# A change to a kernel

A Trainium2 kernel in raw Bass for eight cores. Each change is traced through the code before it is run; then its result is given, and at the end why.

## The inputs

From the reference program:

~~~python
kernel_name = 'mk_decoder_postln_d2_seqx_r8_44b737'
~~~

The reference program's inputs, by name, type and shape, before any split over the cores:

~~~text
x: float32 [32, 64, 256]
ctx_1024: float32 [32, 64, 128]
mask_BxS2_bf1: bool [32, 64]
L0_attn_Wq: float32 [256, 256]
L0_attn_Wk: float32 [16, 256]
L0_attn_Wv: float32 [16, 256]
L0_attn_Wo: float32 [256, 256]
L0_xattn_Wq: float32 [256, 2048]
L0_xattn_Wk: float32 [128, 2048]
L0_xattn_Wv: float32 [128, 2048]
L0_xattn_Wo: float32 [2048, 256]
L0_xattn_gq: float32 [128]
L0_xattn_gk: float32 [128]
L0_ffn_w_gate: int8 [256, 1024]
L0_ffn_w_up: int8 [256, 1024]
L0_ffn_w_down: int8 [1024, 256]
L0_ffn_s_gate: float32 [1024]
L0_ffn_s_up: float32 [1024]
L0_ffn_s_down: float32 [256]
L1_attn_Wq_c: float32 [256, 64]
L1_attn_Wq_up: float32 [64, 2048]
L1_attn_Wk: float32 [256, 128]
L1_attn_Wv: float32 [256, 128]
L1_attn_W_comp: float32 [4096, 128]
L1_attn_q_norm_w: float32 [128]
L1_attn_k_norm_w: float32 [128]
L1_attn_sink: float32 [16]
L1_attn_Wg: float32 [4, 512, 256]
L1_attn_Wo: float32 [1024, 256]
L1_xattn_Wq: float32 [256, 2048]
L1_xattn_Wk: float32 [128, 1024]
L1_xattn_Wv: float32 [128, 1024]
L1_xattn_Wo: float32 [2048, 256]
L1_ffn_wq_gate: int32 [704, 256]
L1_ffn_s_gate: float32 [704]
L1_ffn_wq_up: int32 [704, 256]
L1_ffn_s_up: float32 [704]
L1_ffn_wq_down: int32 [256, 704]
L1_ffn_s_down: float32 [256]
~~~

## The kernel

This version passes the check below. Parts that the changes do not touch are left out, as marked.

~~~python
from contextlib import ExitStack
import concourse.bass as bass
from concourse import mybir
F32 = mybir.dt.float32
BF16 = mybir.dt.bfloat16
F32R = mybir.dt.float32r
I32 = mybir.dt.int32
I8 = mybir.dt.int8
U8 = mybir.dt.uint8
ALU = mybir.AluOpType
ACT = mybir.ActivationFunctionType
AX = mybir.AxisListType
NCORES = 8
P = 128
B, T, D = 32, 64, 256
CB = B // NCORES
CN = CB * T
NT = CN // P
KD = D // P
H, HD = 16, 128
NP = H // 2
NU = H // 4
KV = 8
NB = 4
W1 = T + NB
# ... lines 26 to 31 left out
KEY_BANK = {("kt0", 2): 4, ("kt0", 3): 5, ("kt0", 6): 4, ("kt0", 7): 5}
def step_order():
    both = (0, 1)
    turned0, valued0 = (lambda p: [("vt0", p)] if p < NP else []), (lambda p: [("v0", p, j) for j in both])
    early = [("k0", i) for i in range(8)] + turned0(0) + turned0(1)
    for p in range(NP - 1):
        early += valued0(p) + turned0(p + 2)
    early += [("kt0", 0), ("kt0", 1)] + valued0(NP - 1)
# ... lines 40 to 51 stand in the diff
STEPS, STEP_AT = step_order()
LAST_V1 = {b: max((n for n in STEPS if n[0] == "v1" and STEP_AT[n][1] == b), key=STEPS.index) for b in (0, 1, 7)}
class Order:
    def __init__(self, eng, sem):
        self.eng, self.sem, self.n = eng, sem, 0
    def count(self, ins):
        ins.then_inc(self.sem, 1)
        self.n += 1
        return self.n
    def then(self, ins):
        self.eng.wait_ge(self.sem, self.count(ins))
def build(nc, a, out):
    ctx = ExitStack()
    step_no = {name: n for name, (n, _, _) in STEP_AT.items()}
    with ctx:
        def sb(name, shape, dt=F32):
            return ctx.enter_context(nc.sbuf_tensor(name, shape, dt))
        def sem(name):
            return ctx.enter_context(nc.semaphore(name))
# ... lines 71 to 74 left out
        def view(region, at, *shape):
# ... lines 76 to 78 left out
            v = region[:, at:at + n]
# ... lines 80 to 93 left out
        early = sb("early", [P, 456])
        late = sb("late", [P, 828])
        Y = sb("Y", [P, NT, D])
        VT = sb("VT", [P, 2, 2 * CN])
        Eflat = sb("E", [P, 2 * 8 * W1])
# ... lines 99 to 104 left out
        ones = sb("ones", [P, P])
# ... lines 106 to 117 left out
        cb = sb("cb", [P, 2, 8, NB + 1])
# ... lines 119 to 124 left out
        eps5, eps6, eps6b, minus128 = (eps[:, i:i + 1] for i in range(4))
        ps = ctx.enter_context(nc.psum_tensor("ps", [P, 8, 512], F32))
        XT, a0k_w, a0v_w = view(first, 0, KD, CN), view(first, 512, KD, P), view(first, 768, KD, 16)
        ident, causal, headmask, ctxT = view(early, 0, P), view(early, P, T), view(early, 192, 8), view(early, 200, CN)
        keep, blockmask, cols = view(late, 0, T), view(late, 64, NB), view(late, 68, 40)
        cos1, sin1, turn1 = view(late, 108, T), view(late, 172, T)[0:64], view(late, 236, T)
        sd0, sd1, sinkB = view(late, 300, D), view(late, 556, D), view(late, 812, H)
        HI, LO = view(HLr, 0, 1024), view(HLr, 1024, 1024)
        gq_c, gk_c, gqk_c = cols[:, 0:1], cols[:, 1:2], cols[:, 2:3]
        qw_c, kw_c, qkw_c = cols[:, 3:4], cols[:, 4:5], cols[:, 5:6]
# ... lines 135 to 137 left out
        x1v_w, x1o_w, x1k_w, up_w = view(S1, 0, KV, HD), view(S1, 1024, H, D), view(S1, 5120, KV, HD), view(S1, 6144, NU, 4, P)
        f1_f32, f1_tail = view(S1, 0, 4096), view(S1, 4096, D)
# ... lines 140 to 153 left out
        qcT, keysT, vals = view(S7, 0, CN), view(S7, 256, CB, W1), view(S7, 528, CB, HD)
        l1t1, l1t2, l1k = (view(S7, 1040 + CN * j, CN) for j in range(3))
        rotA, rotB = view(S7, 1808, 2, 2 * CN), view(S7, 2832, 2, 2 * CN)
        keysS = view(S7, 5136, CB, W1)
        x1q_hi = view(S7r, 1040, KD, H * HD)
        ckv, ckt, kwB = view(S7, 3856, HD)[0:16], view(S7, 3984, HD)[0:16], view(S7, 4112, HD)[0:16]
        cq_w, k1_w, v1_w = view(small, 0, KD, 64), view(small, 128, KD, HD), view(small, 384, KD, HD)
        raw0 = view(HL, 0, 1536).bitcast(I32)
# ... lines 162 to 170 left out
        E = Eflat[:].rearrange("p (r g k) -> p r g k", r=2, k=W1)
        ksq = view(S4, 0, 8, 512)
        x_hi, x_lo = (r[:, 0:KD * CN].rearrange("p (k n) -> p k n", k=KD) for r in (HI, LO))
        f1_raw = [f1_f32[:, 1408 * j:1408 * (j + 1)].rearrange("p (k n) -> p k n", n=FF1N) for j in range(2)]
        f1_parts = ((f1g, f1_raw[0], slice(0, P), (slice(None), slice(0, FF1N))),
                    (f1u, f1_raw[1], slice(0, P), (slice(None), slice(0, FF1N))),
                    (f1d, f1_f32[:, 2816:4096].rearrange("p (j n) -> p j n", n=D), slice(0, P), (slice(0, 5), slice(None))),
                    (f1d, f1_tail[0:64], slice(0, 64), (5, slice(None))))
        h_hi, h_lo = (r[:, KD * CN:2 * KD * CN].rearrange("p (k n) -> p k n", k=2) for r in (HI, LO))
        (d_x, d_first, d_early, d_a0, d_a0o, d_xv, d_xq, d_const, d_f0, d_l1, d_l1o, d_up, d_comp, d_x1, d_kw, d_x1q, d_f1, d_ck, d_out) = (
            sem("d_" + n) for n in ("x", "first", "early", "a0", "a0o", "xv", "xq", "const", "f0", "l1", "l1o", "up", "comp", "x1", "kw",
                                    "x1q", "f1", "ck", "out"))
# ... lines 183 to 189 stand in the diff
            sem("a0_" + n) for n in ("w", "qmm", "kmm", "vmm", "q", "k", "vbd", "kbd"))
        k_sq, k_red, k_ln, k_rs, k_norm = (sem("k_" + n) for n in ("sq", "red", "ln", "rs", "norm"))
        q_sq, q_sum, r_ln, r_row, r_T, r_rq = (sem(n) for n in ("q_sq", "q_sum", "r_ln", "r_row", "r_T", "r_rq"))
        rope_done, plain_done, rot_read = sem("rope_done"), sem("plain_done"), sem("rot_read")
        f0_cvt, f1_cvt, f1_hi, f1_int = (sem(n) for n in ("f0_cvt", "f1_cvt", "f1_hi", "f1_int"))
        q1_whi, q1_wlo, q1_xhi, q1_xlo = (sem("q1_" + n) for n in ("whi", "wlo", "xhi", "xlo"))
        g_mm, g_cp = sem("g_mm"), sem("g_cp")
        f_xhi, f_xlo, f_mm, f_silu, f_hid, f_hhi, f_hlo, f_down = (
            [sem(f"f{i}_{n}") for i in range(2)] for n in ("xhi", "xlo", "mm", "silu", "hid", "hhi", "hlo", "down"))
        (l_qcmm, l_qc, l_kmm, l_kcp, l_vmm, l_ckmm, l_cksum, l_ksq, l_ksum, l_kln, l_krs, l_keys, l_v, l_ckss, l_ckln, l_ckrs, l_ckv, l_ckT) = (
            sem("l_" + n) for n in ("qcmm", "qc", "kmm", "kcp", "vmm", "ckmm", "cksum", "ksq", "ksum", "kln", "krs", "keys", "v", "ckss", "ckln",
                                    "ckrs", "ckv", "ckT"))
        class Unit:
            s_done = s_free = z_ready = tanh = exp = cz = cexp = p_ready = t_done = pt_ready = v_done = ot_a = ot_v = o_done = None
        def unit(n, *more):
            U = Unit()
            U.s_done, U.s_free, U.exp, U.p_ready, U.t_done, U.pt_ready, U.o_done = (
                sem(f"{n}_{w}") for w in ("s_done", "s_free", "exp", "p_ready", "t_done", "pt_ready", "o_done"))
            return U, [sem(f"{n}_{w}") for w in more]
        U0, (U0.v_done, U0.ot_v) = unit("sa0", "v_done", "ot_v")
        U1, (U1.z_ready,) = unit("xa0", "z_ready")
# ... lines 211 to 216 left out
        def bank(i, n=512):
            return ps[:, i, 0:n]
        def step_bank(*step):
            return STEP_AT[step][1]
        def wait_copied(eng, *step):
            _, b, use = STEP_AT[step]
            eng.wait_ge(step_free[b], use)
# ... lines 224 to 226 left out
        def _(sp):
# ... lines 228 to 230 left out
            load(early[:], a["early"], d_early)
# ... lines 232 to 239 left out
            load(late[:], a["late"], d_const)
# ... lines 241 to 244 left out
            sp.wait_ge(step_mm, step_no["v0", NP - 1, 1] + 1)
# ... lines 246 to 249 left out
            sp.wait_ge(step_mm, step_no["q0", NP - 1] + 1)
# ... lines 251 to 255 left out
            sp.wait_ge(l_ckv, 1)
            for b in range(CB):
                sp.dma_start(vals[T:W1, b, :], ckv[NB * b:NB * b + NB, :]).then_inc(d_ck, 16)
            sp.wait_ge(step_mm, step_no["v1", NP - 1, 1] + 1)
            raw1 = f1_f32.bitcast(I32)
            load(raw1, a["f1"], d_f1)
            load(f1_tail[0:64].bitcast(I32), a["f1_tail"], d_f1)
# ... lines 263 to 268 left out
        def _(g):
            order = Order(g, g_own)
            g.memset(ones[:], 1.0).then_inc(const_g, 1)
# ... lines 272 to 281 left out
            for b in range(CB):
                g.tensor_tensor(kbd[:, b, :].rearrange("p (h k) -> p h k", k=T),
                                k0T[:, b * T:(b + 1) * T].unsqueeze(1).broadcast_to([P, 8, T]),
                                headmask.unsqueeze(2).broadcast_to([P, 8, T]), ALU.mult).then_inc(a0_kbd, 1)
            for i in range(8):
# ... lines 287 to 289 left out
                g.tensor_tensor(ksq[:, i, :], raw, raw, ALU.mult).then_inc(k_sq, 1)
# ... lines 291 to 295 left out
            for i in range(8):
                t, q = i % 2, i // 2
                raw = kraw[:, t, 4 * q:4 * q + 4, :]
                g.tensor_tensor(raw, raw, krs0[:, t, 4 * q:4 * q + 4].unsqueeze(2).broadcast_to([P, 4, HD]),
                                ALU.mult).then_inc(k_norm, 1)
# ... lines 301 to 304 left out
            for n, (w, src, p, at) in enumerate(f1_parts):
                g.wait_ge(f1_hi, n + 1)
                lo, hi = w[1][(p,) + at], w[0][(p,) + at].bitcast(F32)
# ... lines 308 to 315 left out
            for w in f1g + f1u:
                g.tensor_scalar(w[:, :, FF1N:FF1P], ones[:].rearrange("p (k n) -> p k n", k=KD), 0.0, None, ALU.mult).then_inc(f1_cvt, 1)
        @block.tensor
        def _(pe):
            mm = pe.matmul
            issued = []
            def step(*name):
                n = len(issued)
                assert STEPS[n] == name, (STEPS[n], name)
                issued.append(name)
                _, b, use = STEP_AT[name]
                if use >= 2:
                    pe.wait_ge(step_free[b], use - 1)
                return b
            def transposes(L):
                for t in range(NT):
                    pe.wait_ge(ln_done, NT * (L - 1) + t + 1)
                    for k in range(KD):
                        last = pe.transpose(ps[:, 7, k * CN + t * P:k * CN + (t + 1) * P], X[:, t, k * P:(k + 1) * P], ident)
                last.then_inc(xt_psum, 1)
            def cross_keys0(i):
                t, q = i % 2, i // 2
                b = step("k0", i)
# ... lines 339 to 342 left out
                mm(bank(b), ctxT[:, t * P:(t + 1) * P], xk_w[:, q * 512:(q + 1) * 512], start=True, stop=True).then_inc(step_mm, 1)
            def cross_keysT0(i):
                b = step("kt0", i)
                pe.wait_ge(k_norm, 2 * (i // 2) + 2)
                for l in range(2):
                    for t in range(NT):
                        last = pe.transpose(ps[:, b, l * CN + t * P:l * CN + (t + 1) * P], kraw[:, t, 2 * i + l, :], ident)
                last.then_inc(step_mm, 1)
            def values_turned(vt, slot, kv_w):
                b = step(vt, slot)
                for l in range(2):
                    last = mm(ps[:, b, l * CN:(l + 1) * CN], kv_w[:, 2 * slot + l, :], ctxT, start=True, stop=True, skip_group_check=True)
                last.then_inc(step_mm, 1)
            def values_out(vo, p, half, o_w, slot, shared):
                b = step(vo, p, half)
                wait_copied(pe, "vt" + vo[1], slot)
                for j in range(2):
                    for l in range(2):
                        s = 2 * half + j
                        x = VT[:, slot % 2, (p % 2 if shared else l) * CN + s * T:(p % 2 if shared else l) * CN + (s + 1) * T]
                        last = mm(ps[64 * l:64 * l + 64, b, j * D:(j + 1) * D], x, o_w[:, 2 * p + l, :], start=True, stop=True,
                                  skip_group_check=True)
                last.then_inc(step_mm, 1)
# ... lines 366 to 370 left out
            def values0(p):
                if p % 4 == 0:
                    pe.wait_ge(d_xo[p // 4], 16)
                for half in range(2):
                    values_out("v0", p, half, xo_w, p, False)
                turned0(p + 2)
            def turned1(gr):
                if gr == 0:
                    pe.wait_ge(d_x1, 16)
                values_turned("vt1", gr, x1v_w)
            def values1_pair(p):
                for half in range(2):
                    values_out("v1", p, half, x1o_w, p // 2, True)
            def keys1(i):
                b = step("k1", i)
                for l in range(2):
                    last = mm(ps[:, b, l * CN:(l + 1) * CN], x1k_w[:, 2 * i + l, :], ctxT, start=True, stop=True, skip_group_check=True)
                last.then_inc(step_mm, 1)
            def queries(name, i, w):
                b = step(name, i)
                for l in range(2):
                    h = 2 * i + l
                    for k in range(KD):
                        last = mm(ps[:, b, l * CN:(l + 1) * CN], w[:, k, h * HD:(h + 1) * HD], XT[:, k, :], start=k == 0, stop=k == 1,
                                  skip_group_check=True)
                last.then_inc(step_mm, 1)
# ... lines 397 to 403 left out
            def turned_sums(u):
                wait_copied(pe, "qr", u)
                wait_copied(pe, "qn", u)
                if u == 0:
                    pe.wait_ge(const_g, 7)
                    pe.wait_ge(y_read, 4)
                for i in range(2):
                    for a in range(2):
                        last = mm(ps[32 * a:32 * a + 32, scale_bank(2), 0:CN], picks[:, i, 3 - u:35 - u], SQ1[:, u % 2, i, a, :],
                                  start=u == 0 and i == 0, stop=u == NU - 1 and i == 1, skip_group_check=True)
                last.then_inc(q_sum, 1)
            def query_scales(n):
                m = (P, P, 64)[n]
                pe.wait_ge(r_row, n + 1)
                for t in range(NT):
                    last = pe.transpose(ps[:, scale_bank(n), t * P:t * P + m], rrows[n][0:m, t * P:(t + 1) * P], ident[0:m, 0:m])
                last.then_inc(r_T, 1)
            def score(U, u, b, w, keys, masked=False):
                if masked:
                    mm(bank(b), identb[:], vmaskb[:].rearrange("p q t l k -> p (q t l k)"), start=True, stop=False, skip_group_check=True)
                for q in range(2):
                    for t in range(NT):
                        for l in range(2):
                            h = 4 * u + 2 * q + l
                            for j in range(2):
# ... lines 429 to 431 left out
                                else:
                                    o = ps[64 * j:64 * j + 64, b + q, (t * 2 + l) * W1:(t * 2 + l + 1) * W1]
                                last = mm(o, qT[:, h, s * T:(s + 1) * T], keys(h, s), start=not masked, stop=True, skip_group_check=True)
                last.then_inc(U.s_done, 1)
            def turn_pairs(U, u):
                pe.wait_ge(U.p_ready, u + 1)
                for q in range(2):
                    for t in range(NT):
                        g = (q * NT + t) * 2
                        last = pe.transpose(ps[:, 2 + u % 2, (q * NT + t) * P:(q * NT + t + 1) * P],
                                            E64[:, u % 2, g:g + 2, :].rearrange("p l k -> p (l k)"), ident)
                last.then_inc(U.t_done, 1)
            def weigh_pairs(U, L, u):
# ... lines 445 to 447 left out
                for q in range(2):
                    for t in range(NT):
                        for j in range(2):
                            last = mm(ps[64 * j:64 * j + 64, 6, t * D:(t + 1) * D], PTx[:, u % 2, q, t, j * T:(j + 1) * T],
# ... lines 452 to 455 left out
            for k in range(KD):
                last = mm(ps[:, 2, 0:CN], a0k_w[:, k, :], XT[:, k, :], start=k == 0, stop=k == 1)
            last.then_inc(a0_kmm, 1)
            for b in range(CB):
                for j in range(2):
                    for k in range(KD):
                        last = mm(ps[64 * j:64 * j + 64, 3, b * 32 + 16 * j:b * 32 + 16 * j + 16], XT[:, k, b * T:(b + 1) * T],
                                  a0v_w[:, k, :], start=k == 0, stop=k == 1, skip_group_check=True)
            last.then_inc(a0_vmm, 1)
            def score0(u):
# ... lines 466 to 473 left out
                mm(bank(4 + u % 2), identb[:], causalb[:].rearrange("p h k -> p (h k)"), start=True, stop=False, skip_group_check=True)
                for j in range(2):
                    last = mm(ps[64 * j:64 * j + 64, 4 + u % 2, :], q0T[:, hf, t * P + 64 * j:t * P + 64 * j + 64], kbd[:, 2 * t + j, :],
# ... lines 477 to 481 left out
            for i in range(2):
                for k in range(KD):
                    last = mm(ps[:, 5, i * CN:(i + 1) * CN], a0q_w[:, k, i * P:(i + 1) * P], XT[:, k, :], start=k == 0, stop=k == 1,
# ... lines 485 to 495 left out
            for u in range(4):
                t, hf = divmod(u, 2)
                pe.wait_ge(U0.p_ready, u + 1)
                for m in range(4):
                    last = pe.transpose(ps[:, 3, m * P:(m + 1) * P], e0[:, u % 2, m * P:(m + 1) * P], ident)
# ... lines 501 to 505 left out
                for m in range(4):
                    for j in range(2):
                        last = mm(ps[32 * m:32 * m + 32, 2, j * T:(j + 1) * T], v0bd[:, 2 * t + j, :], PT0[:, m * P + j * T:m * P + (j + 1) * T],
# ... lines 509 to 518 left out
                last = mm(Yp[:, t, :], OT0[:, u % 2, :], a0o_w[:, hf, :], start=u == 0, stop=hf == 1, skip_group_check=True)
# ... lines 520 to 554 left out
            turned1(0)
            turned1(1)
# ... lines 557 to 560 left out
            values1_pair(0)
            values_out("v1", 1, 0, x1o_w, 0, True)
            transposes(2)
            values_out("v1", 1, 1, x1o_w, 0, True)
            def ffn(i, weights):
# ... lines 566 to 571 left out
                for j in range(nj + 2):
                    if j < nj:
                        if j >= 2:
                            pe.wait_ge(f_hid[i], j - 1)
                        for n, (w, x) in enumerate(gu):
                            if j == 0 and x is x_lo:
                                pe.wait_ge(f_xlo[i], 1)
                            for s in range(2):
                                for k in range(KD):
                                    last = mm(ps[:, 2 + 2 * s + j % 2, 0:CN], w[s][:, k, j * P:(j + 1) * P], x[:, k, :],
                                              start=n == 0 and k == 0, stop=n == len(gu) - 1 and k == 1, skip_group_check=True)
                        last.then_inc(f_mm[i], 1)
                    if j >= 2:
# ... lines 585 to 588 left out
                        for n, (h, w) in enumerate(downs):
                            if h is h_lo:
                                pe.wait_ge(f_hlo[i], q + 1)
                            for t in range(NT):
                                last = mm(Yp[:, t, :], h[0:m, q % 2, t * P:(t + 1) * P], w[2][0:m, q, :],
# ... lines 594 to 598 left out
            turned1(2)
            values1_pair(2)
            values_out("v1", 3, 0, x1o_w, 1, True)
            transposes(3)
            values_out("v1", 3, 1, x1o_w, 1, True)
            pe.wait_ge(xt_ready, 2)
            pe.wait_ge(d_l1, 16)
            for k in range(KD):
                for j in range(2):
                    last = mm(ps[64 * j:64 * j + 64, 2, 0:CN], cq_w[:, k, :], XT[:, k, :], start=k == 0, stop=k == 1, skip_group_check=True)
            last.then_inc(l_qcmm, 1)
            for k in range(KD):
                last = mm(ps[:, 3, 0:CN], k1_w[:, k, :], XT[:, k, :], start=k == 0, stop=k == 1)
            last.then_inc(l_kmm, 1)
            def score3(u):
                pe.wait_ge(rope_done, 2 * u + 2)
# ... lines 615 to 621 stand in the diff
            def compressed():
                pe.wait_ge(d_comp, 16)
                for n in range(4 * KD):
                    m4, k = divmod(n, KD)
                    for g in range(4):
                        m = 4 * m4 + g
                        last = mm(ps[32 * g:32 * g + 16, 5, 0:HD], XT[:, k, m:CN:16], comp_w[:, KD * m + k, :], start=n == 0,
# ... lines 629 to 643 stand in the diff
                first.then_inc(step_mm, 1)
# ... lines 645 to 650 stand in the diff
            compressed()
            pe.wait_ge(l_qc, 1)
# ... lines 653 to 669 stand in the diff
            def group_product(u):
                pe.wait_ge(U3.ot_v, u + 1)
                pe.wait_ge(U3.ot_a, u + 1)
                if u == 0:
                    pe.wait_ge(d_l1o, 16)
                    pe.wait_ge(r_rq, 3)
                    wait_copied(pe, *LAST_V1[7])
                else:
                    pe.wait_ge(g_cp, u)
                for half in range(KD):
                    for h in range(4):
                        last = mm(ps[:, 7, half * CN:(half + 1) * CN], wg_w[:, 4 * u + h, half * P:(half + 1) * P], OTu[:, u % 2, :, h, :],
                                  start=h == 0, stop=h == 3, skip_group_check=True)
                last.then_inc(g_mm, 1)
            def project(u):
                pe.wait_ge(g_cp, u + 1)
                if u == 0:
                    pe.wait_ge(y_read, 4)
                for half in range(KD):
                    for t in range(NT):
# ... lines 690 to 701 stand in the diff
                    for t in range(NT):
                        for l in range(2):
# ... lines 704 to 715 stand in the diff
                    for j in range(2):
                        o = bank(t).rearrange("p (q l m) -> p q l m", q=2, l=2)[:, :, :, j * T:(j + 1) * T]
                        last = mm(o, vals[0:W1, 2 * t + j, :], PTl[0:W1, :, t, :, j * T:(j + 1) * T], start=True, stop=True,
                                  skip_group_check=True)
                last.then_inc(U3.v_done, 1)
                if u + 2 < NU:
                    score3(u + 2)
# ... lines 723 to 735 left out
            for i in range(NP):
                b = step("q1", i)
# ... lines 738 to 741 left out
                for l in range(2):
                    h = 2 * i + l
                    for n, (w, x) in enumerate(((x1q_hi, x_hi), (x1q_lo, x_hi), (x1q_hi, x_lo))):
                        if x is x_lo and h == 0:
                            pe.wait_ge(q1_xlo, 1)
                        for k in range(KD):
                            last = mm(ps[:, b, l * CN:(l + 1) * CN], w[:, k, h * HD:(h + 1) * HD], x[:, k, :], start=n == 0 and k == 0,
                                      stop=n == 2 and k == 1, skip_group_check=True)
                last.then_inc(step_mm, 1)
# ... lines 751 to 763 left out
            for _ in range(3):
                mm(bank(0), ident, VO[:, 0, 0:2, :].rearrange("p b n -> p (b n)"), start=True, stop=True)
# ... lines 766 to 771 left out
        def _(act):
            act_ = act.activation
            def step_copy(dst, step):
                n, b, _ = STEP_AT[step]
                act.wait_ge(step_mm, n + 1)
                act_(dst, bank(b), ACT.Copy).then_inc(step_free[b], 1)
            def xt_copy(n):
                act.wait_ge(xt_psum, n)
                act_(XT.rearrange("p k n -> p (k n)"), bank(7), ACT.Copy).then_inc(xt_ready, 1)
            def ln_rstd(L):
                act.wait_ge(ln_var, L + 1)
                act_(std[:], mv[:, :, 1], ACT.Ln, bias=eps5).then_inc(ln_log, 1)
                act.wait_ge(ln_log, L + 1)
                act_(rstd[:], std[:], ACT.Exp, scale=-0.5).then_inc(ln_std, 1)
            def values_copy(vo, p, half):
                step_copy(VO[:, p, 2 * half:2 * half + 2, :].rearrange("p b n -> p (b n)"), (vo, p, half))
            def q_scales(n, scale, bias):
                m = (P, P, 64)[n]
                act.wait_ge(q_sum, (NU // 2, NU, 2 * NU)[n])
                act_(rrows[n][0:m], ps[0:m, scale_bank(n), 0:CN], ACT.Ln, scale=scale, bias=bias[0:m]).then_inc(r_ln, 1)
                act.wait_ge(r_ln, n + 1)
                act_(rrows[n][0:m], rrows[n][0:m], ACT.Exp, scale=-0.5).then_inc(r_row, 1)
            act.preload_act_table_set("natural_log_exp_and_others")
# ... lines 795 to 810 left out
            for u in range(4):
# ... lines 812 to 815 left out
                for p in (2 * u, 2 * u + 1):
                    if p < NP - 1:
                        values_copy("v0", p, 1)
# ... lines 819 to 822 left out
                if u == 1:
                    act.wait_ge(k_red, 8)
                    act_(kss[:], kss[:], ACT.Ln, scale=1.0 / HD, bias=eps5).then_inc(k_ln, 1)
                    act.wait_ge(k_ln, 1)
                    act_(krs0[:], kss[:], ACT.Exp, scale=-0.5).then_inc(k_rs, 1)
            def turned_keys(i):
                n, b, _ = STEP_AT["kt0", i]
                act.wait_ge(step_mm, n + 1)
                act_(kT0[:, 2 * i:2 * i + 2, :].rearrange("p h n -> p (h n)"), bank(b), ACT.Copy, scale=gqk_c).then_inc(step_free[b], 1)
# ... lines 832 to 835 left out
            values_copy("v0", NP - 1, 1)
# ... lines 837 to 853 left out
            def turned1(gr):
                step_copy(VT[:, gr % 2, :], ("vt1", gr))
# ... lines 856 to 862 left out
            act.wait_ge(step_mm, last_n + 1)
# ... lines 864 to 871 left out
            turned1(0)
            turned1(1)
# ... lines 874 to 876 left out
            values_copy("v1", 0, 0)
            ln_rstd(1)
            values_copy("v1", 0, 1)
            def ffn(i, sg, xt_no, L):
# ... lines 881 to 886 left out
                if i == 0:
                    values_copy("v1", 1, 1)
# ... lines 889 to 901 left out
                act.preload_act_table_set("natural_log_exp_and_others")
            ffn(0, sg0, 2, 2)
            turned1(2)
            values_copy("v1", 2, 0)
            ln_rstd(2)
            values_copy("v1", 2, 1)
            xt_copy(3)
            values_copy("v1", 3, 1)
            act.wait_ge(l_qcmm, 1)
            act_(qcT, ps[:, 2, 0:CN], ACT.Copy).then_inc(l_qc, 1)
            def plain_copy(u):
                n, b, _ = STEP_AT["qn", u]
                act.wait_ge(step_mm, n + 1)
# ... lines 915 to 919 left out
                act_(SQ1[:, u % 2, 1].rearrange("p a m -> p (a m)"), bank(b), ACT.Square).then_inc(step_free[b], 1)
            def turned_squares(u):
                _, b, _ = STEP_AT["qr", u]
                act.wait_ge(rot_read, u + 1)
                act_(SQ1[:, u % 2, 0].rearrange("p a m -> p (a m)"), bank(b), ACT.Square).then_inc(step_free[b], 1)
            act.wait_ge(l_kcp, 1)
            act_(l1k, ps[:, 3, 0:CN], ACT.Square).then_inc(l_ksq, 1)
            plain_copy(0)
            act.wait_ge(l_cksum, 1)
            act_(ckv, ckt, ACT.Square, accum_out=cks[:, 0:1]).then_inc(l_ckss, 1)
            act.wait_ge(l_ckss, 1)
            act_(cks[:, 1:2], cks[:, 0:1], ACT.Ln, scale=1.0 / HD, bias=eps6[0:16]).then_inc(l_ckln, 1)
            act.wait_ge(l_ckln, 1)
            act_(cks[:, 2:3], cks[:, 1:2], ACT.Exp, scale=-0.5).then_inc(l_ckrs, 1)
            act.wait_ge(const_v, 3)
            act_(sinkexp8[:], sinkexp8[:], ACT.Exp).then_inc(const_a, 1)
            act.wait_ge(l_ksum, 1)
            act_(l1k, ps[:, 2, 0:CN], ACT.Ln, scale=1.0 / HD, bias=eps6).then_inc(l_kln, 1)
            act.wait_ge(l_kln, 1)
            act_(l1k, l1k, ACT.Exp, scale=-0.5).then_inc(l_krs, 1)
# ... lines 940 to 948 stand in the diff
                act.wait_ge(U3.tanh, u + 1)
                for q in range(2):
                    for l in range(2):
# ... lines 952 to 967 stand in the diff
                if u >= 1:
                    act.wait_ge(U3.v_done, u)
                act_(PT[0:W1, :].rearrange("p (q m) -> p q m", q=2), ps[0:W1, 4:6, :], ACT.Copy).then_inc(U3.pt_ready, 1)
                act.wait_ge(U3.v_done, u + 1)
                if u >= 2:
                    act.wait_ge(U3.o_done, u - 1)
                act_(OTu[:, u % 2, 1].rearrange("p h m -> p (h m)"), bank(1), ACT.Copy).then_inc(U3.ot_a, 1)
                if u + 2 < NU:
                    exp3(u + 2)
                if u == 0:
                    act.wait_ge(d_x1q, 16)
                    act.wait_ge(rope_done, NP)
# ... lines 980 to 988 stand in the diff
                step_copy(kT1[:, 2 * k:2 * k + 2, :].rearrange("p h n -> p (h n)"), ("k1", k))
                if k == 2:
                    ln_rstd(3)
            act.wait_ge(xt_psum, 4)
            act_(x_hi.rearrange("p k n -> p (k n)"), bank(7), ACT.Copy).then_inc(q1_xhi, 1)
            for i in range(NP):
# ... lines 995 to 999 left out
            def ffn1_high(u):
                if u == 0:
                    act.wait_ge(f1_int, 5)
                for w, src, p, at in f1_parts[u:u + 1]:
                    act_(w[0][(p,) + at], src, ACT.Copy).then_inc(f1_hi, 1)
# ... lines 1005 to 1014 left out
        def _(v):
            order = Order(v, v_own)
            tt, ts_, red = v.tensor_tensor, v.tensor_scalar, v.tensor_reduce
            def layer_norm(L, scale_row=None, beside=None):
# ... lines 1019 to 1021 left out
                else:
                    tt(Y[:], Yp, scale_row.unsqueeze(1).broadcast_to([P, NT, D]), ALU.mult).then_inc(y_read, 1)
# ... lines 1024 to 1032 left out
                if beside:
                    beside()
                v.wait_ge(ln_std, L + 1)
                for t in range(NT):
                    ts_(X[:, t, :], Y[:, t, :], mv[:, t, 0:1], rstd[:, t:t + 1], ALU.subtract, ALU.mult).then_inc(ln_done, 1)
# ... lines 1038 to 1040 left out
            def step_wait(step):
                v.wait_ge(step_mm, step_no[step] + 1)
                return step_bank(*step)
            def values_copy(vo, p, half):
                b = step_wait((vo, p, half))
                v.tensor_copy(VO[:, p, 2 * half:2 * half + 2, :].rearrange("p b n -> p (b n)"), bank(b)).then_inc(step_free[b], 1)
            v.memset(minus128, -128.0)
# ... lines 1048 to 1051 left out
            order.then(v.tensor_copy(identb[:], ident))
# ... lines 1053 to 1063 left out
            def raw_keys(i):
                t, q = i % 2, i // 2
                b = step_wait(("k0", i))
                v.tensor_copy(kraw[:, t, 4 * q:4 * q + 4, :].rearrange("p h n -> p (h n)"), bank(b)).then_inc(step_free[b], 1)
            def key_sums(i):
                t, q = i % 2, i // 2
                v.wait_ge(k_sq, i + 1)
                red(kss[:, t, 4 * q:4 * q + 4], ksq[:, i, :].rearrange("p (h n) -> p h n", n=HD), AX.X, ALU.add).then_inc(k_red, 1)
# ... lines 1072 to 1081 left out
            def masks():
                order.then(ts_(vmaskb[:, 0, :, 0, :], vmask8[:], -1.0, 1e30, ALU.add, ALU.mult))
# ... lines 1084 to 1086 left out
            def sinks():
                order.then(ts_(sinkneg[:], sinkB, 0.0, -1.0, ALU.max, ALU.mult))
# ... lines 1089 to 1096 left out
            def divide0(u):
# ... lines 1098 to 1101 left out
                tt(e, e, over(rs[:], T), ALU.mult).then_inc(U0.p_ready, 1)
            raw_keys(0)
            v.wait_ge(d_a0, 16)
            for f in range(2):
                w = a0q_w[:, KD * f:KD * f + KD, :]
                order.then(tt(w, w, rot0[:, f, :].unsqueeze(1).broadcast_to([P, KD, D]), ALU.mult))
# ... lines 1108 to 1114 left out
            for u in range(4):
                values_copy("v0", 2 * u, 0)
# ... lines 1117 to 1122 left out
                if u == 2:
                    v.wait_ge(d_const, N_CONST)
                    order.then(tt(gqk_c, gq_c, gk_c, ALU.mult))
                    tt(qkw_c, qw_c, kw_c, ALU.mult).then_inc(const_v, 1)
# ... lines 1127 to 1130 left out
                if u < 3:
                    values_copy("v0", 2 * u + 1, 0)
            v.wait_ge(const_v, 2)
            def turned_keys(i):
                b = step_wait(("kt0", i))
                v.tensor_scalar(kT0[:, 2 * i:2 * i + 2, :].rearrange("p h n -> p (h n)"), bank(b), gqk_c, None,
                                ALU.mult).then_inc(step_free[b], 1)
            v.wait_ge(d_x, 16)
            layer_norm(0, beside=lambda: values_copy("v0", NP - 1, 0))
            for i in (3, 5, 6, 7):
                turned_keys(i)
            def softmax_max(U, u, beside=None):
# ... lines 1143 to 1147 left out
                if beside:
                    beside()
# ... lines 1150 to 1152 left out
            def softmax_scale(U, u):
                v.wait_ge(U.s_free, u + 1)
                tt(E64[:, u % 2], E64[:, u % 2], over(rq[:, u, :], T), ALU.mult).then_inc(U.z_ready, 1)
            def softmax_divide(U, u, masked=False):
# ... lines 1157 to 1160 left out
                if masked:
                    by_tile = rs[:].rearrange("p (q t l) -> p q t l", q=2, t=NT)
                    order.then(tt(by_tile, by_tile, anykey[:].unsqueeze(1).unsqueeze(3).broadcast_to([P, 2, NT, 2]), ALU.mult))
                tt(e, e, over(rs[:], T), ALU.mult).then_inc(U.p_ready, 1)
# ... lines 1165 to 1177 left out
            for i in range(NP - 1):
                b = step_wait(("q0", i))
                v.tensor_copy(qT[:, 2 * i:2 * i + 2, :].rearrange("p h n -> p (h n)"), bank(b)).then_inc(step_free[b], 1)
# ... lines 1181 to 1194 left out
            softmax_max(U1, 3, beside=lambda: query_scales(1)).then_inc(U1.s_free, 1)
# ... lines 1196 to 1200 left out
            values_copy("v1", 1, 0)
            def ffn(i, su, xt_no):
# ... lines 1203 to 1207 left out
                for j in range(nj + 1):
                    if j < nj:
                        m = sizes[j]
                        v.wait_ge(f_silu[i], j + 1)
                        v.scalar_tensor_tensor(out=silu_b[0:m, j % 2, :], in0=ps[0:m, 4 + j % 2, 0:CN], scalar=su[0:m, j:j + 1],
                                               in1=silu_b[0:m, j % 2, :], op0=ALU.mult, op1=ALU.mult).then_inc(f_hid[i], 1)
# ... lines 1214 to 1220 left out
            values_copy("v1", 3, 0)
# ... lines 1222 to 1226 left out
            v.wait_ge(l_kmm, 1)
            tt(r3(l1t1[0:64, :]), r3(ps[0:64, 3, 0:CN]), cosb, ALU.mult)
            tt(r3(l1t2[0:32, :]), r3(ps[32:64, 3, 0:CN]), sinb[32:64], ALU.mult)
            order.then(tt(r3(l1t2[32:64, :]), r3(ps[0:32, 3, 0:CN]), sinb[0:32], ALU.mult))
            v.tensor_copy(l1t1[64:P, :], ps[64:P, 3, 0:CN]).then_inc(l_kcp, 1)
            order.then(tt(l1t1[0:64, :], l1t1[0:64, :], l1t2[0:64, :], ALU.add))
            def rotate(u):
                b = step_wait(("qr", u))
                straight = tt(r3(rotA[:, u % 2, :]), r3(bank(b)), cosq, ALU.mult)
                straight.then_inc(rot_read, 1)
                b = step_wait(("qp", u))
                crossed = tt(r3(rotB[:, u % 2, :]), r3(bank(b)), turnq, ALU.mult)
                crossed.then_inc(step_free[b], 1)
                v.wait_ge(rot_read, u + 1)
                wait_copied(v, "qp", u)
                for q, rows in ((0, slice(0, 64)), (1, slice(64, P))):
                    h = 4 * u + 2 * q
                    tt(qT[rows, h:h + 2, :].rearrange("p h n -> p (h n)"), rotA[rows, u % 2, :], rotB[rows, u % 2, :],
                       ALU.add).then_inc(rope_done, 1)
            v.wait_ge(l_ckmm, 1)
            order.then(v.tensor_copy(ckt, ps[0:16, 5, 0:HD]))
            for g in range(1, 4):
                add = tt(ckt, ckt, ps[32 * g:32 * g + 16, 5, 0:HD], ALU.add)
                if g < 3:
# ... lines 1251 to 1258 stand in the diff
            rotate(1)
            v.wait_ge(l_krs, 1)
            v.wait_ge(l_kcp, 1)
# ... lines 1262 to 1268 stand in the diff
            rotate(2)
            rotate(3)
            query_scales(2)
            v.wait_ge(const_a, 1)
            def out_copy3(u):
                v.wait_ge(U3.v_done, u + 1)
# ... lines 1275 to 1277 left out
            def front3(u):
# ... lines 1279 to 1282 left out
                tt(e.rearrange("p (q g) k -> p q g k", q=2), ps[:, score_bank3(u):score_bank3(u) + 2, 0:4 * W1].rearrange("p q (g k) -> p q g k", k=W1),
                   rq[:, u, :].rearrange("p (q g) -> p q g", q=2).unsqueeze(3).broadcast_to([P, 2, 4, W1]), ALU.mult).then_inc(U3.s_free, 1)
            def compressed3(u):
# ... lines 1286 to 1288 left out
                order.then(tt(c[:, :, 0:NB], e[:, :, T:W1], blockmask.unsqueeze(1).broadcast_to([P, 8, NB]), ALU.add))
                order.then(v.tensor_copy(c[:, :, NB:NB + 1].rearrange("p g k -> p (g k)"), sink8[:, u, :]))
                order.then(red(mx[:], c, AX.X, ALU.max))
                tt(c, c, over(mx[:], NB + 1), ALU.subtract).then_inc(U3.cz, 1)
            def back3(u):
                e, sw, c = E[:, u % 2], E[:, u % 2, :, 0:T], cb[:, u % 2]
                v.wait_ge(U3.exp, 4 * u + 4)
                order.then(tt(sw, sw, keep.unsqueeze(1).broadcast_to([P, 8, T]), ALU.mult))
# ... lines 1297 to 1306 left out
                tt(e[:, :, T:W1], c[:, :, 0:NB], over(cinv[:], NB), ALU.mult)
                v.wait_ge(v_own, inverse)
                tt(sw, sw, over(rs[:], T), ALU.mult).then_inc(U3.p_ready, 1)
            def group_copy(u):
                v.wait_ge(g_mm, u + 1)
                if u >= 2:
                    v.wait_ge(U3.o_done, u - 1)
                v.tensor_copy(VT[:, u % 2, :], bank(7)).then_inc(g_cp, 1)
# ... lines 1315 to 1323 stand in the diff
                    group_copy(u - 1)
                if u + 1 < NU:
                    back3(u + 1)
                out_copy3(u)
                if u + 2 < NU:
                    front3(u + 2)
# ... lines 1330 to 1344 left out
def tables():
# ... lines 1346 to 1353 left out
    part = np.arange(D) % 16
    sign0 = np.where(part % 8 < 4, f(-1), f(1))
# ... lines 1356 to 1358 left out
    return {
        "ident": np.eye(P, dtype=f),
        "causal": np.where(seen, f(0), f(NEG)).astype(f),
        "keep": seen.astype(f),
        "blockmask": np.where(np.arange(NB)[None, :] * 16 + 15 < tok[:, None], f(0), f(NEG)).astype(f),
        "cos0": np.cos(fr0)[np.arange(D) // 16, part % 4].astype(f),
        "sin0": (np.sin(fr0)[np.arange(D) // 16, part % 4] * sign0).astype(f),
# ... lines 1366 to 1369 left out
def layouts(i):
# ... lines 1371 to 1396 left out
    plain = np.stack([np.concatenate([up4[:, :, 1, a][..., 64:], up4[:, :, 0, a][..., 64:]], 2) for a in range(2)], 2)
    up = np.concatenate([up[:, :, 0:2], plain, up[:, :, 2:4]], 2)
    a0_q = np.concatenate([qT[:, (heads + straight).ravel()], qT[:, (heads + partner).ravel()]], 0)
    shared = {
# ... lines 1401 to 1403 left out
        "late": side(c["keep"], c["blockmask"], columns(g["L0_xattn_gq"]), columns(g["L0_xattn_gk"]), gap,
# ... lines 1405 to 1423 left out
    own = [{"first": side(folded(xT[i]), a0_kv), "early": side(c["ident"], c["causal"], c["headmask"], ctxT[i]), "x": x[i],
# ... lines 1425 to 1437 left out
~~~

## The check

Each version is built for the chip and then run in the instruction-level simulator with its race detector on. The run must end, and the outputs must be finite and agree with the reference within bounds. A version can fail by a data race, a semaphore race, a deadlock, NaN or inf, wrong values, a read of memory that it has not written, or a refusal by the build. The simulator fills memory that was never written with NaN and refuses most reads of bytes that still belong to an earlier tile. The race detector takes semaphore waits and drains, with what follows from them, as order. Queue order serves between TensorE's matmuls and transposes, except in the row-tile case below; on another engine it does not order a compute instruction's write after an earlier compute instruction's read, whatever the distance. It also counts as data races, when nothing orders them, two engines on one PSUM bank and 32-partition quadrant, reads included; two matmuls from different row tiles of one tiling mode into one bank and quadrant; and two Pool instructions in which different Q7 cores both read or both write the same 16 partitions, the cores being counted from each operand's start partition. A wait on an engine's compute instruction covers its earlier compute instructions. Most reads of SBUF or PSUM bytes last written under another tensor's name are refused, padding included.

## Change 1, to the kernel above

~~~diff
--- before.py
+++ after.py
@@ -40,12 +40,15 @@
     turned1, valued1 = (lambda g: [("vt1", g)]), (lambda g: [("v1", p, j) for p in (2 * g, 2 * g + 1) for j in both])
     late = [("kt0", i) for i in range(2, 8)] + [("q0", i) for i in range(NP)]
     late += turned1(0) + turned1(1) + valued1(0) + turned1(2) + valued1(1)
-    rope = [(name, u) for u in range(NU) for name in ("qr", "qp", "qn")] + valued1(2) + turned1(3) + valued1(3)
+    rope = [(name, u) for u in range(NU) for name in ("qr", "qp", "qn")]
+    behind = valued1(2)[0:2] + [("va", 0)] + valued1(2)[2:4] + turned1(3) + valued1(3)
     rest = [("k1", i) for i in range(4)] + [("q1", i) for i in range(NP)]
-    steps, uses, at = early + late + rope + rest, {}, {}
-    threes = {name: (0, 1, 7)[n % 3] for n, name in enumerate(rope)}
+    steps, uses, at = early + late + rope + behind + rest, {}, {}
+    fixed = dict(KEY_BANK)
+    fixed.update(zip(rope, (0, 1, 7, 4, 5, 3, 0, 1, 7, 4, 5, 0)))
+    fixed.update({name: (1, 7, 0)[n % 3] for n, name in enumerate(behind)})
     for n, name in enumerate(steps):
-        b = KEY_BANK[name] if name in KEY_BANK else threes[name] if name in threes else (0, 1, 7)[n % 3] if n < len(early) else n % 2
+        b = fixed[name] if name in fixed else (0, 1, 7)[n % 3] if n < len(early) else n % 2
         uses[b] = uses.get(b, 0) + 1
         at[name] = (n, b, uses[b])
     return steps, at
@@ -183,7 +186,7 @@
         d_xk, d_xo = [sem(f"d_xk{i}") for i in range(2)], [sem(f"d_xo{i}") for i in range(2)]
         v_own, a_own, g_own = sem("v_own"), sem("a_own"), sem("g_own")
         const_v, const_g, const_a = sem("const_v"), sem("const_g"), sem("const_a")
-        step_mm, step_free = sem("step_mm"), {b: sem(f"step_free{b}") for b in (0, 1, 4, 5, 7)}
+        step_mm, step_free = sem("step_mm"), {b: sem(f"step_free{b}") for b in (0, 1, 3, 4, 5, 7)}
         xt_psum, xt_ready = sem("xt_psum"), sem("xt_ready")
         y_done, y_read, ln_var, ln_log, ln_std, ln_done = (sem(n) for n in ("y_done", "y_read", "ln_var", "ln_log", "ln_std", "ln_done"))
         a0_w, a0_qmm, a0_kmm, a0_vmm, a0_q, a0_k, a0_vbd, a0_kbd = (
@@ -615,7 +618,9 @@
                 pe.wait_ge(plain_done, 2 * u + 2)
                 if u == 0:
                     pe.wait_ge(l_keys, 4)
-                    pe.wait_ge(l_v, 1)
+                    wait_copied(pe, "qn", 1)
+                if u == 1:
+                    wait_copied(pe, "qr", NU - 1)
                 if u >= 2:
                     pe.wait_ge(U3.s_free, u)
                 score(U3, u, score_bank3(u), W1, lambda h, s: (keysT, keysS)[h // 2 % 2][:, s, :])
@@ -629,15 +634,16 @@
                                   stop=n == 4 * KD - 1, skip_group_check=True)
                 last.then_inc(l_ckmm, 1)
             def values3():
+                at = step("va", 0)
                 for b in range(CB):
                     for k in range(KD):
-                        last = mm(ps[0:64, 4, b * P:(b + 1) * P], XT[:, k, b * T:(b + 1) * T], v1_w[:, k, :], start=k == 0, stop=k == 1,
+                        last = mm(ps[0:64, at, b * P:(b + 1) * P], XT[:, k, b * T:(b + 1) * T], v1_w[:, k, :], start=k == 0, stop=k == 1,
                                   skip_group_check=True)
-                last.then_inc(l_vmm, 1)
-                pe.wait_ge(l_ksq, 1)
-                mm(ps[:, 2, 0:CN], ones[:], l1k, start=True, stop=True).then_inc(l_ksum, 1)
+                last.then_inc(step_mm, 1)
             def rope_pair(u):
                 qr, qp = step("qr", u), step("qp", u)
+                if u == 1:
+                    pe.wait_ge(l_cksum, 1)
                 for a in range(2):
                     first = mm(ps[:, qr, a * CN:(a + 1) * CN], up_w[0:64, u, a, :], qcT[0:64, :], start=True, stop=True, skip_group_check=True)
                     second = mm(ps[:, qp, a * CN:(a + 1) * CN], up_w[64:P, u, a, :], qcT[64:P, :], start=True, stop=True, skip_group_check=True)
@@ -645,6 +651,8 @@
                 second.then_inc(step_mm, 1)
             def plain(u):
                 qn = step("qn", u)
+                if u == 1:
+                    pe.wait_ge(l_kcp, 1)
                 for a in range(2):
                     last = mm(ps[:, qn, a * CN:(a + 1) * CN], up_w[0:64, u, 2 + a, :], qcT[0:64, :], start=True, stop=True, skip_group_check=True)
                 last.then_inc(step_mm, 1)
@@ -653,17 +661,20 @@
             pe.wait_ge(d_up, 16)
             rope_pair(0)
             plain(0)
-            values3()
+            pe.wait_ge(l_ksq, 1)
+            mm(ps[:, 2, 0:CN], ones[:], l1k, start=True, stop=True).then_inc(l_ksum, 1)
             rope_pair(1)
             plain(1)
+            turned_sums(0)
+            rope_pair(2)
+            plain(2)
             pe.wait_ge(l_ckv, 1)
-            pe.wait_ge(l_kcp, 1)
-            pe.transpose(ps[:, 3, 0:16], ckv, ident[0:16, 0:16]).then_inc(l_ckT, 1)
-            turned_sums(0)
-            for u in range(2, NU):
-                rope_pair(u)
-                plain(u)
-                turned_sums(u - 1)
+            pe.transpose(ps[:, 2, CN:CN + 16], ckv, ident[0:16, 0:16]).then_inc(l_ckT, 1)
+            turned_sums(1)
+            rope_pair(3)
+            plain(3)
+            turned_sums(2)
+            values1_pair(4)
             score3(0)
             turned_sums(NU - 1)
             score3(1)
@@ -690,12 +701,11 @@
                         last = mm(Yp[:, t, :], VT[:, u % 2, half * CN + t * P:half * CN + (t + 1) * P], wo_w[:, KD * u + half, :],
                                   start=u == 0 and half == 0 and t == 0, stop=u == NU - 1 and half == KD - 1, skip_group_check=True)
                 last.then_inc(y_done if u == NU - 1 else U3.o_done, 1)
-            values_out("v1", 4, 0, x1o_w, 2, True)
+            values3()
             query_scales(2)
-            values_out("v1", 4, 1, x1o_w, 2, True)
             values1_pair(5)
             turned1(3)
-            values1_pair(6)
+            values_out("v1", 6, 0, x1o_w, 3, True)
             for u in range(NU):
                 pe.wait_ge(U3.p_ready, u + 1)
                 for q in range(2):
@@ -704,12 +714,14 @@
                             last = pe.transpose(ps[0:W1, 4 + q, (t * 2 + l) * P:(t * 2 + l + 1) * P], E[:, u % 2, (q * NT + t) * 2 + l, :], ident)
                 last.then_inc(U3.t_done, 1)
                 if u == 0:
+                    values_out("v1", 6, 1, x1o_w, 3, True)
                     values1_pair(7)
                 if u >= 1:
                     group_product(u - 1)
                 pe.wait_ge(U3.pt_ready, u + 1)
                 if u == 0:
                     pe.wait_ge(d_ck, 16 * CB)
+                    wait_copied(pe, "va", 0)
                     for b in range(2):
                         wait_copied(pe, *LAST_V1[b])
                 for t in range(NT):
@@ -940,9 +952,13 @@
             for u in range(NU):
                 if u >= 1:
                     plain_copy(u)
+                if u == NU - 1:
+                    values_copy("v1", 4, 0)
                 turned_squares(u)
             q_scales(2, 1.0, eps6b)
-            def exp3(u):
+            act.preload_act_table_set("exp_and_others")
+            values_copy("v1", 4, 1)
+            def exp3(u, beside=None):
                 act.wait_ge(U3.s_free, u + 1)
                 sw = E[:, u % 2, :, 0:T]
                 act_(sw, sw, ACT.Tanh, scale=1.0 / 50.0).then_inc(U3.tanh, 1)
@@ -952,16 +968,17 @@
                         h = 4 * u + 2 * q + l
                         x = E[:, u % 2, 4 * q:4 * q + 4, 0:T].rearrange("p (t l) k -> p l t k", l=2)[:, l]
                         act_(x, x, ACT.Exp, scale=50.0, bias=sinkneg[:, h:h + 1]).then_inc(U3.exp, 1)
+                if beside:
+                    beside()
                 act.wait_ge(U3.cz, u + 1)
                 act_(cb[:, u % 2], cb[:, u % 2], ACT.Exp).then_inc(U3.cexp, 1)
-            values_copy("v1", 4, 0)
-            values_copy("v1", 4, 1)
+            def first_values():
+                values_copy("v1", 5, 0)
+                values_copy("v1", 5, 1)
+                turned1(3)
             exp3(0)
-            values_copy("v1", 5, 1)
-            turned1(3)
-            exp3(1)
+            exp3(1, first_values)
             values_copy("v1", 6, 0)
-            values_copy("v1", 6, 1)
             values_copy("v1", 7, 0)
             for u in range(NU):
                 act.wait_ge(U3.t_done, u + 1)
@@ -980,9 +997,11 @@
                     act.wait_ge(d_ck, 16 * CB)
                 cut = slice(512 * u, 512 * u + 512)
                 act_(x1q_hi[:, :, cut], x1q_w[:, :, cut], ACT.Copy).then_inc(q1_whi, 1)
-                act.wait_ge(d_f1, 32)
-                part = f1_f32[:, 1024 * u:1024 * u + 1024]
-                act_(part, part.bitcast(I32), ACT.Identity, bias=minus128).then_inc(f1_int, 1)
+                if u == 2:
+                    act.wait_ge(d_f1, 32)
+                for c in ((), (), (0, 1), (2, 3))[u]:
+                    part = f1_f32[:, 1024 * c:1024 * c + 1024]
+                    act_(part, part.bitcast(I32), ACT.Identity, bias=minus128).then_inc(f1_int, 1)
             act_(f1_tail[0:64], f1_tail[0:64].bitcast(I32), ACT.Identity, bias=minus128[0:64]).then_inc(f1_int, 1)
             act.preload_act_table_set("natural_log_exp_and_others")
             for k in range(4):
@@ -1251,8 +1270,6 @@
                     order.then(add)
             add.then_inc(l_cksum, 1)
             rotate(0)
-            v.wait_ge(l_vmm, 1)
-            v.tensor_copy(vals[0:T, :, :].rearrange("p b n -> p (b n)"), ps[0:T, 4, :]).then_inc(l_v, 1)
             v.wait_ge(l_ckrs, 1)
             v.wait_ge(d_kw, 16)
             v.scalar_tensor_tensor(out=ckv, in0=ckt, scalar=cks[:, 2:3], in1=kwB, op0=ALU.mult, op1=ALU.mult).then_inc(l_ckv, 1)
@@ -1262,7 +1279,7 @@
             v.scalar_tensor_tensor(out=keysT[:, :, 0:T], in0=r3(l1t1), scalar=qkw_c, in1=r3(l1k), op0=ALU.mult,
                                    op1=ALU.mult).then_inc(l_keys, 1)
             v.wait_ge(l_ckT, 1)
-            ts_(keysT[:, :, T:W1], ps[:, 3, 0:16].rearrange("p (b n) -> p b n", n=NB), qw_c, None, ALU.mult).then_inc(l_keys, 1)
+            ts_(keysT[:, :, T:W1], ps[:, 2, CN:CN + 16].rearrange("p (b n) -> p b n", n=NB), qw_c, None, ALU.mult).then_inc(l_keys, 1)
             v.wait_ge(l_keys, 2)
             for lower, upper in ((slice(0, 64), slice(64, P)), (slice(64, P), slice(0, 64))):
                 v.tensor_copy(keysS[lower], keysT[upper]).then_inc(l_keys, 1)
@@ -1315,9 +1332,11 @@
             front3(0)
             compressed3(0)
             front3(1)
-            values_copy("v1", 5, 0)
+            b = step_wait(("va", 0))
+            v.tensor_copy(vals[0:T, :, :].rearrange("p b n -> p (b n)"), ps[0:T, b, :]).then_inc(step_free[b], 1)
             back3(0)
             compressed3(1)
+            values_copy("v1", 6, 1)
             values_copy("v1", 7, 1)
             for u in range(NU):
                 if u >= 1:
~~~

### Trace

1. The diff, hunk by hunk.
 - `step_order`: `rope` keeps only qr/qp/qn, with banks (0,1,7,4,5,3,0,1,7,4,5,0). `behind` takes (1,7,0) cyclically and gains `("va", 0)`.
 - `step_free` gains bank 3.
 - `score3`: u=0 drops `l_v` and waits for qn 1; u=1 waits for qr 3.
 - `values3` becomes a step. `rope_pair(1)` waits `l_cksum`; `plain(1)` waits `l_kcp`.
 - PE order: ksum moves up after `plain(0)`, `turned_sums` interleave, the ckT transpose goes to bank 2 columns CN:CN+16, and `values1_pair(4)` precedes `score3(0)`.
 - PE after `project`: `values3()`, fewer v1 steps before the loop, v1 6 1 inside it, and a `va` wait before the vals product.
 - Act: v1 4 copies move, a table preload is added, `exp3` gets `beside`, and the int conversion is regrouped.
 - Vector: the vals copy moves after `front3(1)`, ckT is read from bank 2, and v1 6 1 is copied here.

2. Banks by hand. qr0..3 = 0,4,0,4; qp0..3 = 1,5,1,5; qn0..3 = 7,3,7,0. behind: v1 4 0=1, v1 4 1=7, va=0, v1 5 0=1, v1 5 1=7, vt1 3=0, v1 6 0=1, v1 6 1=7, v1 7 0=0, v1 7 1=1. Bank 4 was used by kt0 2 and kt0 6, so qr1 is use 3 and qr3 use 4. Bank 5 gives the same counts for qp1 and qp3. Bank 3 has a single use, qn1.

3. Does the PE issue match the `STEPS` assert? Issue: qr0 qp0 qn0, u=1, u=2, u=3, v1 4 0, v1 4 1, va, v1 5 0, v1 5 1, vt1 3, v1 6 0, then in trip u=0 v1 6 1, v1 7 0, v1 7 1. The list is the same, so the assert holds.

4. Is bank 5 free for qp1? `compressed()` wrote it and Vector adds from it into `ckt`. The last add increments `l_cksum`, and `rope_pair(1)` waits `pe.wait_ge(l_cksum, 1)`. That covers the reads.

5. Is bank 3 free for qn1? Readers of the key product are Vector up to `l_kcp` and Act's Square, which increments `l_ksq`. PE waits `l_ksq` before ksum and `l_kcp` in `plain(1)`. Both readers are finished.

6. Bank 2 now holds ksum and ckT. Act reads ksum with the Ln after `l_ksum`; does the transpose follow it? `l_ckv` alone reaches back only to `l_ckrs`, earlier on Act. But `turned_sums(0)` precedes it with `wait_copied(pe, "qr", 0)`, whose increment comes from `turned_squares(0)`, after the Ln and Exp on Act. The order exists. Vector's read of ckT leads to `l_keys` 4, waited in `score3(0)`.

7. Row tiles: qr and qn use rows 0:64, qp uses rows 64:128. Every reuse of a bank waits for the previous copy, so no two row tiles meet in one bank. qn3 in bank 0 waits for qr2's square; va in bank 0 waits for qn3's copy.

8. Which banks do the first two scores use? The definition of `score_bank3` is left out. `front3` reads two adjacent banks from it, and `score` writes `b + q`. `score3(0)` and `score3(1)` have no `s_free` wait between them, so their pairs must differ. Banks 0, 1 and 7 carry steps in this interval; that leaves 2,3 and 4,5. The new waits, qn1 (bank 3) at u=0 and qr3 (bank 4) at u=1, fit 2,3 for u=0 and 4,5 for u=1.

9. Question: is bank 5 drained of qp3 when `score3(1)` writes its q=1 half there? In `rotate(3)` Vector issues `straight` on bank 4, which increments `rot_read` to 4, then `crossed` on bank 5, which increments `step_free[5]` to 4. Act's `turned_squares(3)` waits only `rot_read` 4, reads bank 4 and increments `step_free[4]` to 4. PE's `wait_copied(pe, "qr", NU - 1)` is therefore satisfied by a chain that contains `straight`, not the later `crossed`.

10. Other waits on PE before that write: `rope_done` at u=1 is 2*1+2 = 4, which is the end of `rotate(1)`; 8 would be needed to cover `rotate(3)`. `plain_done` 4 concerns Act. `turned_sums(3)` waits qr3 and qn3, both incremented by Act. v1 4 0 in bank 1 waits for qp2, so it covers `rotate(2)` only. v1 4 1 waits qn2. `l_keys` 4 is earlier on Vector than `rotate(2)`. No printed PE wait names `step_free[5]` at 4. `query_scales(2)` comes after the score. Some of `plain_copy` is left out, but it runs before `turned_squares(3)` and the printed chain gives it no link to `crossed` of u=3.

11. So a Vector read of bank 5 and a TensorE write of bank 5, on all quadrants, have no order. The Trainium skill (PSUM) says two engines on one bank and quadrant must be semaphore-guarded, as the hardware does not arbitrate. If the score pairs were the other way round, `score3(0)` would write 4,5 with even less: it waits for neither qr3 nor qp3. Either assignment leaves the conflict.

12. Previously `qp` used banks 0, 1 and 7, apart from the score banks, so no such wait was needed; the move of qp3 into bank 5 creates the need.

13. Deadlock check. Act copies v1 4 0 before `turned_squares(3)`; PE issues v1 4 0 after `turned_sums(2)`, needing only qp2. vt1 3 in bank 0 needs Vector's va copy, which follows `front3(1)`; both scores and `query_scales(2)` are earlier on PE. v1 6 0 needs Act's v1 5 0 copy inside `exp3(1)`, before its `cz` wait. v1 6 1 comes after `p_ready` 1, from `back3(0)`, which Vector issues before its v1 6 1 copy. No cycle.

14. The vals copy and the product: `wait_copied(pe, "va", 0)` precedes the first use, and after the vals copy vt1 3 retakes bank 0 through `step_free`. `LAST_V1[7]` becomes v1 6 1, waited before `group_product(0)`. No gap here.

15. Weighing: the build and semaphore order look sound, and values would probably be right in time order, because `crossed` is short. The unordered bank 5 read of qp3 against `score3(1)` exists on every schedule as missing order, so the race detector is expected to report it first.

Verdict before the run: it fails with a data race (chance of passing: 10 in 100).

### Result

The version failed with a data race.

~~~text
PsumBankConflict: PSUM bank conflict (core 0): PE WRITE(ps) and the earlier DVE READ(ps) both use PSUM bank 5, partitions 0-31, and nothing orders them: the earlier instruction is DVE instruction #176 and engine PE is only synchronized with DVE instructions through #175.
Prior Instruction I-2453 : DVE TensorTensor wait:S[step_mm]>=70 out=[dt.float32@S7_set+3344:[[6144, 128], [1, 512]]] in=[dt.float32@ps_set+2560:[[4096, 128], [1, 512]], dt.float32@late_set+236:[[828, 128], [0, 8], [1, 64]]] op=AluOpType.mult  update:S[step_free5]++1
Current Instruction I-1022 :  PE Matmult out=[dt.float32@ps_set+2560:[[4096, 64], [1, 68]]] in=[dt.float32@S7_set+5136:[[6144, 128], [1, 68]], dt.float32@S5_set+1536:[[4096, 128], [1, 64]]] start_tensor_calc=True stop_tensor_calc=True tile_size=(128, 64) tile_position=(0, 0) 
~~~

## Trying a fix

Steps 9 to 11 found this fault. DVE #176, waiting step_mm>=70, is `crossed` for qp3; its step_free5 increment is unwaited on PE. The PE write reads keysS and qT head 6, so it is `score3(1)`, q=1. PE must wait for qp3 beside qr3.

~~~diff
--- before.py
+++ after.py
@@ -622,4 +622,5 @@
                 if u == 1:
                     wait_copied(pe, "qr", NU - 1)
+                    wait_copied(pe, "qp", NU - 1)
                 if u >= 2:
                     pe.wait_ge(U3.s_free, u)
~~~

The new wait is for `step_free[5]` at 4, after kt0 3, kt0 7, qp1 and qp3, so every bank 5 reader precedes `score3(1)`. Vector reaches `rotate(3)` from products that PE issued earlier, and its `query_scales(2)` comes later, so no cycle arises. Banks 2, 3 and 4 look covered. The remaining risk is a second fault in the reordered copies or left-out lines. Chance of passing: 82 in 100.

The patched version passed the check.

The pass confirms that waiting for qp3's reader closes the reported race and leaves nothing else for the check to find; it shows nothing of a chip, where the patched version was not run. The patch cures the fault. It gives up only the overlap of `crossed` in `rotate(3)` with `score3(1)`. The wait could also stand inside `score`, before the q=1 products, since q=0 goes to bank 4. The forecast's "Banks 2, 3 and 4 look covered" rests partly on the left-out `score_bank3`.

## Why change 1 failed

The deciding rule comes from the check's text: two engines on one PSUM bank and quadrant must be ordered, reads included. Before the change every qp product was in bank 1, which `score3(1)`, in banks 4 and 5, did not write.

A chip is exposed too: the Trainium skill's PSUM page says an overlap raises `PSUM_COLLISION` and gives colliding readers mostly wrong data. A score written before the read would replace part of qp3's product, as `score` fills 4 × 68 = 272 of the bank's 512 columns. Whether the two meet in time was not run.

The trace in hindsight. The verdict was right. Step 9 decided it, with step 10 showing that no other printed wait covers `crossed`. Step 12 is false in "`qp` used banks 0, 1 and 7": the old cycle ran qr, qp, qn over (0, 1, 7), so qp was always in bank 1. Its conclusion stands, since bank 1 is apart from the score pairs. Step 7's "Every reuse of a bank waits for the previous copy" is too wide: it holds for the steps, but `score3(1)` reuses bank 5 without such a wait.

Step 8 inferred `score_bank3` from a left-out line, and step 11 hedged on the opposite assignment. The run settles that `score3(1)` writes bank 5 in its q=1 half. Step 15's "values would probably be right" was not tested by itself. Steps 6, 13 and 14 found no further fault, and the patched version passed the check.

To carry over. When a step's result moves into a PSUM bank that later work reuses outside the step counters, check that the reuse is ordered after every earlier reader of that bank, by a wait or by what follows from one. A count chained from an earlier instruction of the same engine does not cover a later read.
